# A change to a kernel

A Trainium2 kernel in raw Bass. Each change is traced through the code before it is run; then its result is given, and at the end why.

## The kernel

This version passes the check below. Parts that the changes do not touch are left out, as marked.

~~~python
from contextlib import ExitStack
import concourse.bass as bass
import numpy as np
from concourse import mybir
F32 = mybir.dt.float32
F32R = mybir.dt.float32r
I32 = mybir.dt.int32
U8 = mybir.dt.uint8
ALU = mybir.AluOpType
ACT = mybir.ActivationFunctionType
AX_X = mybir.AxisListType.X
P = 128
BANK = 512
B, S, H = 32, 32, 512
TOK = B * S
TT = TOK // P
BT = P // S
KC = H // P
# ... lines 19 to 22 left out
D, HQ, HK = 128, 32, 8
REP = HQ // HK
QW = REP * D
WE = QW + 2 * D
QK = QW + D
PAGES, PS, NPP = 64, 32, 16
L = NPP * PS
KEYS = L + S
NCH = L // P
PPT = P // PS
QS = REP * S
PG = NPP + 1
# ... lines 35 to 39 left out
HALF = D // 2
# ... lines 41 to 46 left out
def f32(ap):
    return ap.bitcast(F32)
class Bench:
    def __init__(self, nc, ctx, prefix):
        self.nc, self.ctx, self.prefix = nc, ctx, prefix
    def sb(self, name, shape, dt=F32):
        return self.ctx.enter_context(self.nc.sbuf_tensor(f"{self.prefix}_{name}", shape, dt))
    def psum(self, name, shape):
        return self.ctx.enter_context(self.nc.psum_tensor(f"{self.prefix}_{name}", shape, F32))
    def sem(self, name):
        return self.ctx.enter_context(self.nc.semaphore(f"{self.prefix}_{name}"))
class Region:
    def __init__(self, nc, prefix, first, size):
        self.nc, self.prefix, self.at, self.end = nc, prefix, first, first + size
    def sb(self, name, shape, dt=F32):
        size = -(-4 * int(np.prod(shape[1:])) // 32) * 32
        assert self.at + size <= self.end, (name, self.at + size - self.end)
        tile = self.nc.alloc_sbuf_tensor_at(f"{self.prefix}_{name}", shape, dt, offset=self.at)
        self.at += size
        return tile
def three_pass(pe, out, w_hi, w_lo, x_hi, x_lo, first, last):
# ... lines 68 to 79 stand in the diff
        fetched = [w1n] + [Region(nc, "lay", at_w1 + i * 4 * KC * H, 4 * KC * H).sb(f"fetched{i}", [P, KC, H]) for i in range(2)]
        RING = len(fetched)
        w1_hi, w1_lo = w1[:, 0], w1[:, 1]
        at_a = nc.sbuf_base
# ... lines 84 to 86 left out
        after_a = Region(nc, "lay", at_a, nc.sbuf_base - at_a)
        low_t = after_a.sb("low_t", [P, TT, P])
        bw_t = after_a.sb("bw_t", [P, H])
        bw_n = m.sb("bw_n", [R, H])
        lab_i = m.sb("lab_i", [P, B], I32)
# ... lines 92 to 97 stand in the diff
        X_PARTS = 4
        W0_TILES = {"dve": range(0, TT // 2), "act": range(TT // 2, TT)}
        w2a = m.sb("w2a", [P, 2, BT, H])
        spare = spare_a[:, 0:2 * H], spare_b[:, 0:2 * H]
        picked = [[w2a[:, r, b] for b in range(BT)] for r in range(2)]
# ... lines 103 to 109 stand in the diff
        pos = m.sb("pos", [P, TT])
        angle = room[:, TT * P + 2 * H:TT * P + 3 * H].rearrange("p (t d) -> p t d", t=TT)
        turns, *trig = (w1n[:, i].rearrange("p (t d) -> p t d", t=TT) for i in range(3))
        nw, nw_neg = (w1n[:, 3, i * 2 * D:(i + 1) * 2 * D].rearrange("p (a d) -> p a d", a=2) for i in range(2))
        ps = [m.psum(f"ps{i}", [P, BANK]) for i in range(8)]
        written = m.sem("written")
        x_in = [m.sem(f"x_in{i}") for i in range(X_PARTS)]
        bw_in = m.sem("bw_in")
        w0_zero = m.sem("w0_zero")
        pads_zero = m.sem("pads_zero")
# ... lines 120 to 129 left out
        split_lo = m.sem("split_lo")
# ... lines 131 to 144 left out
        rope_no = m.sem("rope_no")
        prep = m.sem("prep")
# ... lines 147 to 152 stand in the diff
        for t in range(TT):
            uses += ([("L0", t + 1)] if t + 1 < TT else []) + [("x1T", t)]
        uses += [("low", t) for t in range(TT)]
        uses += [("lowT", t) for t in range(TT)]
        uses += [("L1", t) for t in range(TT)] + [("x2T", 0)]
        for t in range(TT):
            uses += ([("x2T", t + 1)] if t + 1 < TT else []) + [("L2", t)] + ([("x3T", t - 1)] if t else [])
        uses += [("x3T", TT - 1)]
        pos_of = {u: i for i, u in enumerate(uses)}
        splits = [u for u in uses if u[0] in ("x1T", "x3T")]
        split_no = {u: i + 1 for i, u in enumerate(splits)}
        def drained(u):
            kind, i = u
            if kind in ("L0", "L1", "L2"):
                return x_new, TT * int(kind[1]) + i + 1
            if u in split_no:
                return split_lo, split_no[u]
            return {"low": low_ready, "lowT": lowt_ready, "x2T": x2_turned}[kind], i + 1
# ... lines 171 to 195 left out
        def blocks_of(tiles, state):
            for i, s in enumerate(state):
                t, r = tiles[0] + i // BT, slice(i % BT * S, (i % BT + 1) * S)
                yield i // BT, i % BT == BT - 1, w0[r, t, r], w0_all[r, bass.ds(s, 1), :].rearrange("p a d -> p (a d)")
        with nc.Block() as block:
            @block.sync
            def _(sp):
                sp.dma_start(idx[:, 0, :], inp["itok_B_0_15"].rearrange("(a b) -> a b", a=1)).then_inc(idx_in, 16)
                sp.dma_start(idx[:, 1, :], inp["itok_B_3_7"].rearrange("(a b) -> a b", a=1)).then_inc(idx_in, 16)
                x_rows = inp["x"].rearrange("(t b) c h -> (b c) t h", b=BT)
                for i in range(X_PARTS):
                    part = slice(i * TT // X_PARTS, (i + 1) * TT // X_PARTS)
                    sp.dma_start(x[:, part], x_rows[:, part]).then_inc(x_in[i], 16)
                sp.dma_start(a_n[:], inp["lora_a_t"].rearrange("(k p) r -> p k r", p=P)).then_inc(a_in, 16)
                sp.dma_start(lab_i[:], inp["itok_B_0_2"].partition_broadcast(P)).then_inc(lab_in, 16)
                sp.dma_start(bw_n[:], inp["lora_b_t"]).then_inc(bw_in, 16)
# ... lines 212 to 218 stand in the diff
                sp.wait_ge(idx_in, 32)
                adapter = adapters(mybir.EngineType.SP, FETCHED)
                sp.wait_ge(tables_made, 8)
                fetch(0)
                sp.wait_ge(written, pos_of[("L1", TT - 1)] + 1)
                fetch(1)
                fetch(2)
                for t in range(TT):
                    sp.wait_ge(x_new, 2 * TT + t + 1)
# ... lines 228 to 235 stand in the diff
                g.memset(w0, 0.0).then_inc(w0_zero, 1)
                g.memset(ident[:], 0.0).then_inc(ident_made, 1)
                pool.wait_ge(ident_made, 1)
                g.affine_select(out=ident[:], in_=ident[:], compare_op=ALU.not_equal, fill=1.0, base=0,
# ... lines 240 to 247 left out
                g.tensor_tensor(a_lo[:], a_n[:], f32(a_hi[:]), ALU.subtract).then_inc(a_split, 1)
                pool.wait_ge(written, pos_of[("low", TT - 1)] + 1)
# ... lines 250 to 255 left out
                lo, hi = slice(0, HALF), slice(HALF, D)
                def table(i, half, values, weights):
                    w = weights.rearrange("p (a d) -> p a d", a=1).broadcast_to([P, TT, HALF])
                    g.tensor_tensor(tabs[:, i, :, half], values, w, ALU.mult).then_inc(tables_made, 1)
# ... lines 260 to 265 left out
            def _(pe):
                def end(u, ins):
                    ins.then_inc(written, 1)
                pe.wait_ge(ident_made, 2)
                for n, u in enumerate(uses):
                    kind, i = u
                    bank = ps[n % 8]
                    if n >= 8:
                        pe.wait_ge(*drained(uses[n - 8]))
# ... lines 275 to 280 left out
                    elif kind in ("x1T", "x2T", "x3T"):
                        pe.wait_ge(x_new, TT * (int(kind[1]) - 1) + i + 1)
# ... lines 283 to 285 left out
                    elif kind == "low":
                        if i == 0:
                            pe.wait_ge(a_split, 2)
                        pe.wait_ge(split_lo, split_no[("x1T", i)])
                        tok = slice(i * P, (i + 1) * P)
# ... lines 291 to 297 left out
                    elif kind == "L1":
                        pe.wait_ge(split_lo, split_no[("x1T", i)])
# ... lines 300 to 302 left out
                        tok = slice(i * P, (i + 1) * P)
                        for k in range(KC):
                            three_pass(pe, bank[:], xT_hi[:, k, tok], xT_lo[:, k, tok], w1_hi[:, k, :], w1_lo[:, k, :],
                                       k == 0, False)
                        end(u, pe.matmul(bank[:], low_t[:, i, :], bw_t[:], start=False, stop=True))
                    elif kind == "L2":
                        pe.wait_ge(x2_turned, i + 1)
                        pe.wait_ge(w2_fetched[i % RING], (i // RING + 1) * 16)
                        for k in range(KC):
# ... lines 312 to 314 left out
                            for b in range(BT):
                                r = slice(b * S, (b + 1) * S)
                                t = pe.matmul(bank[r, :], x2t[i % 2][:, k, r], weights_of(i, b, k), start=(k == 0), stop=(k == KC - 1))
# ... lines 318 to 323 stand in the diff
                act.wait_ge(idx_in, 32)
                state = states(mybir.EngineType.Activation, W0_TILES["act"])
                act.wait_ge(w0_zero, 1)
                act.wait_ge(w0_all_in, 16)
                for t, last, block_of_w0, weights in blocks_of(W0_TILES["act"], state):
                    placed = act.activation(block_of_w0, weights, ACT.Copy)
                    if last:
                        placed.then_inc(w0_placed["act"], 1)
                def pick(g):
                    t, k = divmod(g, KC)
                    if g >= SLOTS:
# ... lines 335 to 340 stand in the diff
                        act.wait_ge(written, i + 1)
                        if kind == "x3T" and j == 0:
                            act.wait_ge(written, pos_of[("L1", TT - 1)] + 1)
                        act.activation(xT_hi[:, :, j * P:(j + 1) * P], bank[:].rearrange("p (k t) -> p k t", k=KC),
                                       ACT.Copy).then_inc(split_hi, 1)
                    elif kind == "low" and j < KC:
                        if j == 0:
                            act.wait_ge(w1_in, 16)
                        act.activation(w1_hi[:, j, :], w1n[:, j, :], ACT.Copy).then_inc(w1_hi_done, 1)
                    elif kind == "low" and j == KC:
                        act.wait_ge(w1_lo_done, KC)
                        act.dma_start(inv[:], inp["rope_inv_freq"].partition_broadcast(P)).then_inc(rope_in, 16)
                        act.dma_start(len_i[:], inp["itok_B_207_1644"].partition_broadcast(P)).then_inc(rope_in, 16)
                        act.dma_start(nw[:, 0, :], inp["L3_cond_q_norm_w"].partition_broadcast(P)).then_inc(rope_in, 16)
                        act.dma_start(nw[:, 1, :], inp["L3_cond_k_norm_w"].partition_broadcast(P)).then_inc(rope_in, 16)
                    elif kind == "L1" and j == 0:
# ... lines 357 to 363 left out
                    elif kind == "x2T":
                        act.wait_ge(written, i + 1)
                        if j == 0:
                            act.wait_ge(lowt_ready, TT)
                        if j >= 2:
                            act.wait_ge(written, pos_of[("L2", j - 2)] + 1)
                        act.activation(x2t[j % 2], bank[:].rearrange("p (k t) -> p k t", k=KC), ACT.Copy).then_inc(x2_turned, 1)
# ... lines 371 to 376 stand in the diff
                n = [0]
                def link(ins):
# ... lines 379 to 381 left out
                def labels():
                    dve.wait_ge(lab_in, 16)
                    for b in range(BT):
                        r = slice(b * S, (b + 1) * S)
                        t = v.tensor_copy(lab[r, :], lab_i[r, :].rearrange("p (t b) -> p t b", b=BT)[:, :, b])
                    t.then_inc(lab_ready, 1)
                def angles():
# ... lines 389 to 392 left out
                    for b in range(BT):
                        r = slice(b * S, (b + 1) * S)
                        link(v.tensor_copy(pos[r, :], len_i[r, :].rearrange("p (t b) -> p t b", b=BT)[:, :, b]))
                    link(v.tensor_scalar(pos[:], pos[:], base[:, 0:1], None, ALU.add))
                    for t in range(TT):
                        v.tensor_scalar(angle[:, t, :], inv[:], pos[:, t:t + 1], None, ALU.mult)
# ... lines 399 to 401 left out
                def reduce(k, quarter, phase):
# ... lines 403 to 405 left out
                    link(v.tensor_scalar(turns, turns, MAGIC, None, ALU.subtract))
# ... lines 407 to 410 left out
                def pick(g):
                    t, k = divmod(g, KC)
                    if g >= SLOTS:
# ... lines 414 to 419 stand in the diff
                dve.wait_ge(w0_all_in, 16)
                for t, last, block_of_w0, weights in blocks_of(W0_TILES["dve"], state):
                    placed = v.tensor_copy(block_of_w0, weights)
                    if last:
                        placed.then_inc(w0_placed["dve"], 1)
                for i, u in enumerate(uses):
                    bank, kind, j = ps[i % 8], *u
# ... lines 427 to 436 left out
                    if kind == "L2" and j + 1 < TT:
                        for g in range(j * KC + SLOTS, (j + 1) * KC + SLOTS - 1):
# ... lines 439 to 444 stand in the diff
                            dve.wait_ge(x_in[j // (TT // X_PARTS)], 16)
                        if int(kind[1]):
                            dve.wait_ge(x_new, TT * int(kind[1]))
# ... lines 448 to 453 stand in the diff
                        v.tensor_tensor(xT_lo[:, :, t], bank[:].rearrange("p (k t) -> p k t", k=KC), f32(xT_hi[:, :, t]),
                                        ALU.subtract).then_inc(split_lo, 1)
                    elif kind == "low":
                        if j < KC:
                            dve.wait_ge(w1_hi_done, j + 1)
                            v.tensor_tensor(w1_lo[:, j, :], w1n[:, j, :], f32(w1_hi[:, j, :]), ALU.subtract).then_inc(w1_lo_done, 1)
                        dve.wait_ge(written, i + 1)
# ... lines 461 to 471 left out
                    elif kind == "lowT":
                        dve.wait_ge(written, i + 1)
# ... lines 474 to 485 left out
def load_value_page(eng, inp, tile, j, offset, sem):
    r = slice(j % PPT * PS, (j % PPT + 1) * PS)
    eng.dma_start(tile[r, j // PPT, :].bitcast(U8), page_at(inp["L3_cond_v_cache"], offset, PS)).then_inc(sem, 16)
def load_head(eng, inp, c, tile, sem):
    src = inp["wqkv_t"][bass.ds(c, 1)].rearrange("a (k p) e -> p (a k) e", p=P)
    eng.dma_start(tile, src).then_inc(sem, 16)
SL = 8
WO = 2 * 4 * (HQ // SL) * H
# ... lines 494 to 500 stand in the diff
    AHEAD = 4
# ... lines 502 to 505 left out
    with ExitStack() as ctx:
# ... lines 507 to 511 left out
        TABS = 4 * 4 * TT * D
        WT = 2 * 4 * KC * WE
        at_x, at_tabs = first, first + 2 * ROWS
        at_w1, at_w0 = at_tabs + TABS, at_tabs + TABS + WT
        at_wn1 = at_w0 + WT
# ... lines 517 to 526 stand in the diff
        tb = [work.sb(f"tb{i}", [P, QK]) for i in range(2)]
        qn = [work.sb(f"qn{i}", [P, QK]) for i in range(2)]
# ... lines 529 to 535 left out
        free = Region(nc, "att", at_free, first + size - at_free)
        kT = [kT0, free.sb("kT1", [P, PG, HK, PS])]
        q = [q0, free.sb("q1", [P, HK, QS])]
# ... lines 539 to 541 left out
        lens = free.sb("lens", [P, B])
# ... lines 543 to 560 left out
        inv = after_x.sb("inv", [P, B * HK])
# ... lines 562 to 567 left out
        WG = 2
# ... lines 569 to 575 left out
        o_n.append(by_batch(q0[:].rearrange("p h q -> p (h q)")))
        inv_rows.append(by_batch(q[1][:].rearrange("p h q -> p (h q)")))
        x3 = [q0[:].rearrange("p h q -> p (h q)")[:, i * H:(i + 1) * H] for i in range(2)]
        after_kT1 = Region(nc, "out", at_free, 4 * PG * HK * PS)
# ... lines 580 to 585 left out
        raw = [at_x, at_x + GROUP_BYTES, at_room_b, at_room_b + GROUP_BYTES, at_prob, at_wn1, at_masks, at_w1]
        wo = [Region(nc, "out", a, GROUP_BYTES).sb(f"wo{i}", [P, CS, H]) for i, a in enumerate(raw)]
        places = [at_w1 - GROUP_BYTES] + [at_work + i * GROUP_BYTES for i in range(3)]
        places += [raw[0], raw[1], at_w0, at_w0 + GROUP_BYTES]
        places += [raw[2], raw[3], at_w1 + GROUP_BYTES, at_w0 + 2 * GROUP_BYTES]
        places += [raw[4], raw[5], at_prob + GROUP_BYTES, at_prob + 2 * GROUP_BYTES]
        RAW_OF_PLACE = {4: 0, 5: 1, 8: 2, 9: 3, 12: 4, 13: 5}
        places = [Region(nc, "out", a, GROUP_BYTES) for a in places]
        wo_hi = [r.sb(f"wo_hi{g}", [P, WG, H], F32R) for g, r in enumerate(places)]
        wo_lo = [r.sb(f"wo_lo{g}", [P, WG, H], F32R) for g, r in enumerate(places)]
        pair = [m.psum(f"pair{i}", [P, 2 * BANK]) for i in range(3)]
        pps, ppt = pair[0:2], pair[2]
        pt_pair = m.psum("pt", [P, 2 * BANK])
        first_ps, *ps = (a[:].rearrange("p (a k) -> p a k", a=2) for a in (pt_pair, *pair[0:2]))
# ... lines 600 to 606 stand in the diff
        q_squared = m.sem("q_squared")
        squared = m.sem("squared")
# ... lines 609 to 612 left out
        normed = m.sem("normed")
        pool_step = m.sem("pool_step")
# ... lines 615 to 621 stand in the diff
        k_in = [m.sem(f"k_in{i}") for i in range(2)]
        q_in = [m.sem(f"q_in{i}") for i in range(2)]
# ... lines 624 to 631 left out
        padded = m.sem("padded")
# ... lines 633 to 666 left out
        P_UNROLL = 2 * TT
# ... lines 668 to 675 left out
        def loop(eng, body):
            last = HK // 2 - 1
# ... lines 678 to 713 left out
        def load_keys(eng, b, slot, pages):
            load_new_keys(eng, q_d, k_d, b, q[slot], kT[slot], q_in[slot], k_in[slot])
            for j, page in enumerate(pages):
# ... lines 717 to 727 left out
        with nc.Block() as block:
            @block.sync
# ... lines 730 to 744 stand in the diff
                        for i in range(NPP - ACT_PAGES):
                            load_value_page(sp, inp, vc[1], i, pages1[i], v_in[1])
                    sp.wait_ge(q_staged, n + 3)
                    tile = slice(t * BT, (t + 1) * BT)
# ... lines 749 to 769 left out
                for slot in range(2):
                    sp.sem_inc(o_stored[slot], 16)
# ... lines 772 to 801 left out
                def load_x3(t, s):
                    sp.dma_start(x3[s], x3_d[bass.ds(t, 1)].rearrange("a p h -> (a p) h")).then_inc(x3_in[s], 16)
# ... lines 804 to 811 left out
                sp.wait_ge(q_split, (B - 1) * HK)
                sp.wait_ge(k_split, (B - 1) * HK)
# ... lines 814 to 818 left out
                sp.wait_ge(q_split, B * HK)
                load_inv(0, 2)
                store_o(B - 2)
                sp.wait_ge(valued, (B - 1) * HK)
                load_wo(sp, inp, 2, wo[2], wo_in[2])
                load_wo(sp, inp, 3, wo[3], wo_in[3])
                sp.wait_ge(new_turned, B * HK // GROUP)
                load_wo(sp, inp, 4, wo[4], wo_in[4])
                sp.wait_ge(scored, B * HK)
                load_wo(sp, inp, 5, wo[5], wo_in[5])
                sp.wait_ge(o_lo_done, 1)
                sp.sem_inc(o_in[0], 16)
                sp.sem_inc(inv_in[0], 16)
# ... lines 832 to 836 left out
                sp.wait_ge(exped, B * HK)
                load_wo(sp, inp, 6, wo[6], wo_in[6])
                sp.wait_ge(valued, B * HK)
# ... lines 840 to 869 left out
                for slot in range(2):
                    sp.wait_ge(o_stored[slot], (B // 2 + 1) * 16)
# ... lines 872 to 880 left out
            def _(pool):
# ... lines 882 to 889 left out
                def body(it, j, tail):
                    n, s = it * P_UNROLL + j, j % 2
                    last = tail and j == P_UNROLL - 1
# ... lines 893 to 907 left out
                def split(j, n):
                    pool.wait_ge(k_hi_done, n + 1)
                    g.tensor_tensor(k_lo[j % SPLITS][:], kT[j // HK % 2][:, :, j % HK, :], f32(k_hi[j % SPLITS][:]),
                                    ALU.subtract).then_inc(k_split, 1)
                pool.wait_ge(k_split_first, BY_DVE)
                pool.sem_inc(k_split, BY_DVE)
# ... lines 914 to 927 left out
                def split_w_lo(c):
                    s = c * WG // CS
                    pool.wait_ge(w_hi, c + 1)
                    g.tensor_tensor(wo_lo[c][:], wo[s][:, c * WG % CS:c * WG % CS + WG, :], f32(wo_hi[c][:]), ALU.subtract).then_inc(w_lo_pool, 1)
# ... lines 932 to 939 left out
            def _(pe):
# ... lines 941 to 957 left out
                def turn_new(j, group, bank):
                    pe.wait_ge(gathered, group + 1)
                    pe.transpose(bank[:, 0:P], pn[j // GROUP % 2][:].rearrange("p h t -> p (h t)"), ident[:]).then_inc(new_turned, 1)
                def turn_inv(half, bank):
                    pe.wait_ge(inverted, (half + 1) * B // 2 + 1)
                    pe.transpose(bank[:, P:2 * P], inv[:, half * P:(half + 1) * P], ident[:]).then_inc(inv_turned, 1)
# ... lines 964 to 967 left out
                def values(j, n):
                    s, h = j // HK % 2, j % HK
                    cols = slice(h * D, (h + 1) * D)
                    o = o_of(j // GROUP)[:, j % GROUP // PAIR, j % PAIR, :]
                    pe.wait_ge(kept, n + 1)
                    for c in range(NCH):
                        pe.matmul(o, vc[s][:, c, cols], pT[j % 2][:, c, :], start=(c == 0 and j % PAIR == 0), stop=False)
                def new_values(j, group):
                    s, g = j // HK % 2, j // GROUP % 2
                    pe.wait_ge(new_kept, group + 1)
                    for half in range(GROUP // PAIR):
                        r, heads = slice(half * PAIR * S, (half + 1) * PAIR * S), slice(half * PAIR, (half + 1) * PAIR)
# ... lines 980 to 982 left out
                def multiply(j):
                    t, slot = j % TT, j // TT % 2
                    tok = slice(t * P, (t + 1) * P)
                    for out, cols in ((pps[j % 2][:, 0:QW], slice(0, QW)), (pps[j % 2][:, QW:WE], slice(QW, WE))):
                        for k in range(KC):
# ... lines 988 to 1002 stand in the diff
                    if not (tail and j >= P_UNROLL - 2):
                        pe.wait_ge(roped, n + 1)
                        pe.wait_ge(v_staged, n + 1)
                        if t == TT - 2:
                            pe.wait_ge(w_lo_done, (c + 2) * KC)
                        multiply(j + 2)
                    if tail and j == P_UNROLL - 3:
                        pe.wait_ge(padded, 3)
# ... lines 1011 to 1025 left out
                    for h in range(REP + 1):
                        o = ppt[:, h * P:(h + 1) * P]
                        last = pe.transpose(o, qn[j % 2][:, h * P:(h + 1) * P], ident[:])
                    last.then_inc(p_turned, 1)
# ... lines 1030 to 1070 left out
                def output(it, i, tail):
# ... lines 1072 to 1077 left out
                    for c in range(CQ):
                        w = q * CQ + c
                        last = three_pass(pe, py[t], o_hi[i % 2][:, c, :], o_lo[i % 2][:, c, :], wo_hi[w // WG][:, w % WG, :],
                                          wo_lo[w // WG][:, w % WG, :], w == 0, w == CH - 1)
                    last.then_inc(unit_done, 1)
# ... lines 1083 to 1088 left out
            def _(dve):
                v = nc.vector
                for a in (first_ps, *ps):
                    v.memset(a[:, 1, KB:KA], 0.0).then_inc(padded, 1)
                v.tensor_copy(lens[:], len_i[:]).then_inc(lens_ready, 1)
# ... lines 1094 to 1102 left out
                def split_q_hi(g, it, group):
# ... lines 1104 to 1107 left out
                    src, hi, lo = q_part(g, it)
                    v.tensor_copy(hi[:], src).then_inc(q_hi_done, 1)
                def split_q_lo(g, it, group):
                    dve.wait_ge(q_hi_done, group + 1)
                    src, hi, lo = q_part(g, it)
                    v.tensor_tensor(lo[:], src, f32(hi[:]), ALU.subtract).then_inc(q_split, GROUP)
                def minimum(j, n, b):
# ... lines 1115 to 1119 left out
                    dve.sem_inc(may_reduce, 1)
# ... lines 1121 to 1124 left out
                def invert(j, n, b):
                    s = j // HK % 2
                    dve.wait_ge(exped, n + 1)
                    v.reciprocal(inv[:, bass.ds(b * HK, HK)], total[s][:]).then_inc(inverted, 1)
                def keep(j, n):
                    dve.wait_ge(turned, n + 1)
                    v.tensor_copy(pT[j % 2][:], pt[bank_of(j)][:].rearrange("p (c q) -> p c q", c=NCH)).then_inc(kept, 1)
                def split_k_lo(n):
                    dve.wait_ge(k_hi_done, n + 1)
                    v.tensor_tensor(k_lo[n % SPLITS][:], kT[0][:, :, n, :], f32(k_hi[n % SPLITS][:]), ALU.subtract).then_inc(k_split_first, 1)
                def split_lo(k, slot, done):
                    dve.wait_ge(w_hi_done, done)
                    v.tensor_tensor(wt_lo[slot][:, k, :], wn[slot][:, k, :], f32(wt_hi[slot][:, k, :]),
                                    ALU.subtract).then_inc(w_lo_done, 1)
# ... lines 1139 to 1144 left out
                    for slot in range(2):
                        make_mask(slot, slot)
# ... lines 1147 to 1154 stand in the diff
                    t, s = j % TT, j % 2
                    dve.wait_ge(mm_done, n + 1)
                    if not isinstance(n, int) or n >= 2:
                        dve.wait_ge(normed, n - 1)
                    q = pps[s][:, 0:QW].rearrange("p (h d) -> p h d", h=REP)
                    a = ta[s][:, 0:QW].rearrange("p (h d) -> p h d", h=REP)
                    b = tb[s][:, 0:QW].rearrange("p (h d) -> p h d", h=REP)
                    lo, hi = slice(0, HALF), slice(HALF, D)
                    k = pps[s][:, QW:QK]
                    v.tensor_tensor(ta[s][:, QW:QK], k, ck[:, t, :], ALU.mult)
                    v.tensor_tensor(tb[s][:, QW:QW + HALF], k[:, hi], sn_k[:, t, lo], ALU.mult)
                    v.tensor_tensor(tb[s][:, QW + HALF:QK], k[:, lo], sn_k[:, t, hi], ALU.mult).then_inc(k_roped, 1)
                    dve.wait_ge(q_squared, n + 1)
                    v.tensor_tensor(a, q, cq[:, t:t + 1, :].broadcast_to([P, REP, D]), ALU.mult)
                    v.tensor_tensor(b[:, :, lo], q[:, :, hi], sn_q[:, t:t + 1, lo].broadcast_to([P, REP, HALF]), ALU.mult)
                    v.tensor_tensor(b[:, :, hi], q[:, :, lo], sn_q[:, t:t + 1, hi].broadcast_to([P, REP, HALF]), ALU.mult).then_inc(roped, 1)
# ... lines 1171 to 1206 left out
                def split_w_lo(c):
                    s = c * WG // CS
                    dve.wait_ge(w_hi, c + 1)
                    v.tensor_tensor(wo_lo[c][:], wo[s][:, c * WG % CS:c * WG % CS + WG, :], f32(wo_hi[c][:]), ALU.subtract).then_inc(w_lo, 1)
# ... lines 1211 to 1216 left out
                def output(it, i, peeled):
# ... lines 1218 to 1221 left out
                    hi = f32(o_hi[i % 2][:]).rearrange("p c (b t) -> p c b t", b=BT)
                    v.tensor_tensor(dst, src, hi, ALU.subtract).then_inc(o_lo_done, 1)
# ... lines 1224 to 1253 left out
                for j in range(UNROLL):
                    unit(B // 2 - 1, j, True)
# ... lines 1256 to 1269 left out
            def _(act):
                act.sem_inc(q_staged, 2)
# ... lines 1272 to 1280 stand in the diff
                        act.wait_ge(new_turned, group)
                    if h == 0 and (not isinstance(b, int) or b >= 2):
# ... lines 1283 to 1286 left out
                def keep_new(j, group):
                    act.wait_ge(zeroed, 2)
                    act.wait_ge(new_turned, group + 2)
                    for h in range(GROUP):
                        r = slice(h * S, (h + 1) * S)
                        a = act.activation(pnT[j // GROUP % 2][r, h, :], pt[new_bank_of(j)][r, 0:P], ACT.Copy)
                    a.then_inc(new_kept, 1)
                def keep_inv(half, j):
                    act.wait_ge(inv_turned, half + 1)
                    act.activation(invT[:, half, :], pt[new_bank_of(j)][:, P:2 * P], ACT.Copy).then_inc(inv_kept, 1)
# ... lines 1297 to 1299 left out
                def split_k(j, n, it):
# ... lines 1301 to 1304 left out
                    act.activation(k_hi[j % SPLITS][:], kT[j // HK % 2][:, :, j % HK, :], ACT.Copy).then_inc(k_hi_done, 1)
                def v_read(it, j):
                    return units_stored(it, j - 2)
                def squares(it, j, n):
                    act.wait_ge(mm_done, n + 1)
                    if not isinstance(n, int) or n >= 2:
                        act.wait_ge(p_reduced, n - 1)
                    act.activation(sq[j % 2][:, 0:QW], pps[j % 2][:, 0:QW], ACT.Square).then_inc(q_squared, 1)
                    act.wait_ge(k_roped, n + 1)
                    act.activation(sq[j % 2][:, QW:QK], pps[j % 2][:, QW:QK], ACT.Square).then_inc(squared, 1)
                    if not isinstance(n, int) or n >= 4:
                        act.wait_ge(stored[j % 2], v_read(it, j))
                    act.activation(vst[j % 4][:], pps[j % 2][:, QK:WE], ACT.Copy).then_inc(v_staged, 1)
                squares(0, 0, 0)
                squares(0, 1, 1)
                def body(it, j, tail):
                    n, c, t, slot = it * P_UNROLL + j, it * 2 + j // TT, j % TT, j // TT
                    if split_at(t, tail and slot == 1):
                        if t == 0:
                            act.wait_ge(w_in[1 - slot], (it + 1 + slot) * 16)
                        k = SPLIT_AT[t]
                        act.activation(wt_hi[1 - slot][:, k, :], wn[1 - slot][:, k, :], ACT.Copy).then_inc(w_hi_done, 1)
# ... lines 1327 to 1343 left out
                    act.activation(qst[j % 2][:, :, QS:ST], k_src, ACT.Copy).then_inc(q_staged, 1)
# ... lines 1345 to 1352 left out
                def split_w(c):
# ... lines 1354 to 1357 left out
                    if c == 6:
                        act.wait_ge(scored, B * HK)
                    if c == GROUPS - 1:
                        act.wait_ge(inv_stored, 32)
                    act.activation(wo_hi[c][:], wo[s][:, c * WG % CS:c * WG % CS + WG, :], ACT.Copy).then_inc(w_hi, 1)
                def output(it, i):
# ... lines 1364 to 1367 left out
                    if isinstance(u, int) and u == 0:
                        act.wait_ge(k_split, B * HK)
                    src = o_n[o_slot(it, i)].rearrange("p b (c t) -> p c b t", c=CQ)
                    dst = o_hi[i % 2][:].rearrange("p c (b t) -> p c b t", b=BT)
                    act.activation(dst, src, ACT.Copy).then_inc(o_hi_done, 1)
                def unit(it, j, tail):
# ... lines 1374 to 1395 left out
                    if j % GROUP == GROUP - 1:
# ... lines 1397 to 1400 left out
                        for half in range(GROUP // PAIR):
                            h = g % 2 * GROUP + half * PAIR
                            act.activation(ost[j // HK][:, h:h + PAIR, :], o_of(g)[:, half, :, :], ACT.Copy).then_inc(o_staged, 1)
# ... lines 1404 to 1417 left out
def program(nc, inp, out):
    x3_d = nc.dram_tensor("x3_scratch", [TT, P, H], F32).ap()
# ... lines 1420 to 1423 left out
    inv_d = nc.dram_tensor("inv_scratch", [B * HK, P], F32).ap()
    with ExitStack() as ctx:
        m = Bench(nc, ctx, "all")
        ident = m.sb("ident", [P, P])
        room_a = m.sb("room_a", [P, PG * HK * PS])
        at_room_b = nc.sbuf_base
        room_b = m.sb("room_b", [P, NCH * HK * D])
        x = room_a[:, 0:TT * H].rearrange("p (t h) -> p t h", t=TT)
        wn0 = room_b[:, 0:KC * WE].rearrange("p (k e) -> p k e", k=KC)
        kT0 = room_a[:].rearrange("p (j h t) -> p j h t", j=PG, h=HK)
        vc0 = room_b[:].rearrange("p (c x) -> p c x", c=NCH)
        q0 = m.sb("q0", [P, HK, QS])
        table = m.sb("table", [1, B * NPP], I32)
        len_i = m.sb("len_i", [P, B], I32)
        with ExitStack() as early:
            e = Bench(nc, early, "early")
            first = nc.sbuf_base
# ... lines 1441 to 1449 stand in the diff
          "L3_cond_Wo", "L3_cond_q_norm_w", "L3_cond_k_norm_w", "L3_cond_k_cache", "L3_cond_v_cache"]
def inverse_frequencies():
# ... lines 1452 to 1479 left out
~~~

## The check

Each version is built for the chip and then run in the instruction-level simulator with its race detector on. The run must end, and the outputs must be finite and agree with the reference within bounds. A version can fail by a data race, a semaphore race, a deadlock, NaN or inf, wrong values, a read of memory that it has not written, or a refusal by the build. The simulator fills memory that was never written with NaN and refuses most reads of bytes that still belong to an earlier tile.

## Change 1, to the kernel above

~~~diff
--- before.py
+++ after.py
@@ -68,12 +68,11 @@
     pe.matmul(out, w_lo, x_hi, start=first, stop=False)
     pe.matmul(out, w_hi, x_lo, start=False, stop=False)
     return pe.matmul(out, w_hi, x_hi, start=False, stop=last)
-def stage_layers(nc, inp, ident, xT_hi, xT_lo, tabs, len_i, x, spare_a, spare_b, wn0, w_in, x3_d):
+def stage_layers(nc, inp, ident, xT_hi, xT_lo, tabs, len_i, x, spare_a, spare_b, wn, w_in, wt_hi, wt_lo, table, ids_in, x3_d):
     with ExitStack() as ctx:
         m = Bench(nc, ctx, "lay")
         room = tabs[:].rearrange("p a t d -> p (a t d)")
         w0 = room[:, 3 * TT * P:].rearrange("p (t c) -> p t c", t=TT)
-        idx = m.sb("idx", [1, 2, B], I32)
         w1n = m.sb("w1n", [P, KC, H])
         at_w1 = nc.sbuf_base
         w1 = m.sb("w1", [P, 2, KC, H], F32R)
@@ -92,6 +91,9 @@
         lab = m.sb("lab", [P, TT])
         lab_of = m.sb("lab_of", [P, LR])
         low_own = [m.sb(f"low_own{i}", [P, LR]) for i in range(2)]
+        idx = m.sb("idx", [1, 2, B], I32)
+        inv = m.sb("inv", [P, HALF])
+        assert nc.sbuf_base >= at_a + 2 * 2 * 4 * WE
         low = m.sb("low", [P, TT, P])
         w2t = m.sb("w2t", [P, NE, KC, H])
         SLOTS = 3
@@ -103,7 +105,6 @@
         picked.append([x[:, i * H:(i + 1) * H] for x in spare for i in range(2)])
         w0_all = w2a[:, 0, 0].rearrange("p (s d) -> p s d", s=NS0)
         x2t = [low[:, i * KC:(i + 1) * KC, :] for i in range(2)]
-        inv = m.sb("inv", [P, HALF])
         pos_i = m.sb("pos_i", [P, 1], I32)
         row_i = m.sb("row_i", [P, 1], I32)
         base = m.sb("base", [P, 1])
@@ -147,6 +148,8 @@
         reduced = m.sem("reduced")
         trig_done = m.sem("trig_done")
         x3_out = m.sem("x3_out")
+        unit_hi_done = m.sem("unit_hi_done")
+        unit_lo_done = m.sem("unit_lo_done")
         tables_made = m.sem("tables_made")
         w2_fetched = [m.sem(f"w2_fetched{i}") for i in range(RING)]
         uses = [("L0", 0)]
@@ -212,7 +215,7 @@
                 sp.dma_start(w1n[:], inp["w1_t"].rearrange("(k p) o -> p k o", p=P)).then_inc(w1_in, 16)
                 for e in range(NE):
                     sp.dma_start(w2t[:, e], inp["w2_t"][e].rearrange("(k p) o -> p k o", p=P)).then_inc(w2_in, 16)
-                load_head(sp, inp, 0, wn0, w_in)
+                load_head(sp, inp, 0, wn[0], w_in[0])
                 def fetch(t):
                     a = adapter[t]
                     sp.dma_start(fetched[t % RING][:], inp["w2_t"][bass.ds(a, 1)].rearrange("a (k p) o -> p (a k) o", p=P)).then_inc(w2_fetched[t % RING], 16)
@@ -228,8 +231,10 @@
                     if t + RING < TT:
                         fetch(t + RING)
                     sp.dma_start(x3_d[t], x[:, t, :]).then_inc(x3_out, 16)
+                sp.dma_start(table[:], inp["itok_Bx16_0_63"].rearrange("(a b) j -> a (b j)", a=1)).then_inc(ids_in, 16)
+                load_head(sp, inp, 1, wn[1], w_in[1])
                 sp.wait_ge(x3_out, 16 * TT)
-                sp.wait_ge(w_in, 16)
+                sp.wait_ge(w_in[0], 16)
             @block.gpsimd
             def _(pool):
                 g = nc.gpsimd
@@ -318,6 +323,14 @@
                             if k < KC - 1:
                                 t.then_inc(step_used, 1)
                         end(u, t)
+                for n in range(2):
+                    pe.wait_ge(*drained(uses[len(uses) - 8 + n]))
+                pe.wait_ge(split_lo, split_no[("x3T", 0)])
+                for k in range(KC):
+                    pe.wait_ge(unit_lo_done, k + 1)
+                    for out, cols in ((ps[0][:, 0:QW], slice(0, QW)), (ps[1][:, 0:WE - QW], slice(QW, WE))):
+                        three_pass(pe, out, xT_hi[:, k, 0:P], xT_lo[:, k, 0:P], wt_hi[:, k, cols], wt_lo[:, k, cols],
+                                   k == 0, k == KC - 1)
             @block.scalar
             def _(act):
                 act.dma_start(w0_all, inp["w0_t"]).then_inc(w0_all_in, 16)
@@ -335,6 +348,8 @@
                         act.wait_ge(*multiplied(g - SLOTS))
                     for b in share_of(BY_ACT, g):
                         act.activation(picked[g % SLOTS][b], adapter_rows(t, b, k, adapter), ACT.Copy).then_inc(picked_act, 1)
+                def split_hi_of_head(k):
+                    act.activation(wt_hi[:, k, :], wn[0][:, k, :], ACT.Copy).then_inc(unit_hi_done, 1)
                 for i, u in enumerate(uses):
                     bank, kind, j = ps[i % 8], *u
                     if u in split_no:
@@ -371,6 +386,13 @@
                     elif kind == "L2":
                         for g in range(j * KC + SLOTS, min((j + 1) * KC + SLOTS, TT * KC)):
                             pick(g)
+                        if j == TT - 1:
+                            act.wait_ge(w_in[0], 16)
+                            split_hi_of_head(0)
+                            split_hi_of_head(1)
+                            act.wait_ge(written, pos_of[("L2", TT - 1)] + 1)
+                            split_hi_of_head(2)
+                            split_hi_of_head(3)
             @block.vector
             def _(dve):
                 v = nc.vector
@@ -414,6 +436,9 @@
                         dve.wait_ge(*multiplied(g - SLOTS))
                     for b in share_of(BY_DVE, g):
                         v.tensor_copy(picked[g % SLOTS][b], adapter_rows(t, b, k, adapter)).then_inc(picked_dve, 1)
+                def split_lo_of_head(k):
+                    dve.wait_ge(unit_hi_done, k + 1)
+                    v.tensor_tensor(wt_lo[:, k, :], wn[0][:, k, :], f32(wt_hi[:, k, :]), ALU.subtract).then_inc(unit_lo_done, 1)
                 dve.wait_ge(idx_in, 32)
                 state = states(mybir.EngineType.DVE, W0_TILES["dve"])
                 dve.wait_ge(w0_zero, 1)
@@ -439,6 +464,10 @@
                             pick(g)
                     elif kind == "L2":
                         pick(TT * KC - 1)
+                        split_lo_of_head(0)
+                    if u == ("x3T", TT - 1):
+                        split_lo_of_head(2)
+                        split_lo_of_head(3)
                     if kind in ("L0", "L1", "L2"):
                         dve.wait_ge(written, i + 1)
                         if kind == "L0" and j % (TT // X_PARTS) == 0:
@@ -448,6 +477,8 @@
                         v.tensor_tensor(x[:, j, :], x[:, j, :], bank[:], ALU.add).then_inc(x_new, 1)
                     if kind == "L2" and j + 1 < TT:
                         pick((j + 1) * KC + SLOTS - 1)
+                    elif kind == "L2":
+                        split_lo_of_head(1)
                     if u in split_no:
                         dve.wait_ge(split_hi, split_no[u])
                         t = slice(j * P, (j + 1) * P)
@@ -494,7 +525,7 @@
 def load_wo(eng, inp, s, tile, sem):
     w = HQ * D // SL
     eng.dma_start(tile[:], inp["wo_t"][s * w:(s + 1) * w].rearrange("(c p) o -> p c o", p=P)).then_inc(sem, 16)
-def stage_project_attend_output(nc, inp, ident, xT_hi, xT_lo, tabs, wn0, w_in0, table, len_i, q0, kT0, vc0, first, size, at_room_b,
+def stage_project_attend_output(nc, inp, ident, xT_hi, xT_lo, tabs, wn, w_in, wt_hi0, wt_lo0, table, ids_in, len_i, q0, kT0, vc0, first, size, at_room_b,
                          room_a, room_b, q_d, k_d, v_d, o_d, inv_d, x3_d, out_d):
     GROUP = 4
     UNROLL = 2 * HK
@@ -517,10 +548,8 @@
         at_work = at_wn1 + WT // 2
         WORK = 4 * 2 * 4 * QK + 2 * 4 * BT * ST + 4 * 4 * D + 8 * 32
         at_free = at_work + WORK
-        w1_at, w0_at = (Region(nc, "prj", a, WT) for a in (at_w1, at_w0))
-        wn = [wn0, Region(nc, "prj", at_wn1, WT // 2).sb("wn1", [P, KC, WE])]
-        wt_hi = [r.sb(f"wt_hi{i}", [P, KC, WE], F32R) for i, r in enumerate((w0_at, w1_at))]
-        wt_lo = [r.sb(f"wt_lo{i}", [P, KC, WE], F32R) for i, r in enumerate((w0_at, w1_at))]
+        w1_at = Region(nc, "prj", at_w1, WT)
+        wt_hi, wt_lo = ([first_head, w1_at.sb(f"wt_{part}1", [P, KC, WE], F32R)] for part, first_head in (("hi", wt_hi0), ("lo", wt_lo0)))
         work = Region(nc, "prj", at_work, WORK)
         sq = [work.sb(f"sq{i}", [P, QK]) for i in range(2)]
         ta = [work.sb(f"ta{i}", [P, QK]) for i in range(2)]
@@ -600,7 +629,6 @@
         pt = [pt_pair[:, i * BANK:(i + 1) * BANK] for i in range(2)]
         py = [pair[i][:, 0:BANK] for i in range(2)]
         po = pair[2][:].rearrange("p (a g h q) -> p a g h q", a=GROUP // PAIR, g=2, h=PAIR)
-        w_in = [w_in0, m.sem("w_in1")]
         w_hi_done = m.sem("w_hi_done")
         w_lo_done = m.sem("w_lo_done")
         mm_done = m.sem("mm_done")
@@ -615,7 +643,6 @@
         last_added = m.sem("last_added")
         p_turned = m.sem("p_turned")
         q_staged = m.sem("q_staged")
-        ids_in = m.sem("ids_in")
         offsets_made = m.sem("offsets_made")
         stored = [m.sem(f"stored{i}") for i in range(2)]
         lens_ready = m.sem("lens_ready")
@@ -730,15 +757,13 @@
             def _(sp):
                 for s in range(2):
                     sp.sem_inc(stored[s], STORED_AT_FIRST)
-                sp.dma_start(table[:], inp["itok_Bx16_0_63"].rearrange("(a b) j -> a (b j)", a=1)).then_inc(ids_in, 16)
-                load_head(sp, inp, 1, wn[1][:], w_in[1])
                 sp.wait_ge(offsets_made, 1)
                 def body(it, j, tail):
                     n, c, t, slot = it * P_UNROLL + j, it * 2 + j // TT, j % TT, j // TT
                     if t == 0 and not tail:
                         sp.wait_ge(w_hi_done, (c + 1) * KC)
                         sp.wait_ge(w_lo_done, (c + 1) * KC)
-                        load_head(sp, inp, c + 2, wn[slot][:], w_in[slot])
+                        load_head(sp, inp, c + 2, wn[slot], w_in[slot])
                     last_head = tail and slot == 1
                     if last_head and t == TT - 2:
                         sp.wait_ge(mm_done, UNITS)
@@ -988,15 +1013,7 @@
                             last = three_pass(pe, out, xT_hi[:, k, tok], xT_lo[:, k, tok], wt_hi[slot][:, k, cols],
                                               wt_lo[slot][:, k, cols], k == 0, k == KC - 1)
                     last.then_inc(mm_done, 1)
-                def multiply_first():
-                    tok = slice(0, P)
-                    for k in range(KC):
-                        pe.wait_ge(w_lo_done, k + 1)
-                        for out, cols in ((pps[0][:, 0:QW], slice(0, QW)), (pps[0][:, QW:WE], slice(QW, WE))):
-                            last = three_pass(pe, out, xT_hi[:, k, tok], xT_lo[:, k, tok], wt_hi[0][:, k, cols],
-                                              wt_lo[0][:, k, cols], k == 0, k == KC - 1)
-                    last.then_inc(mm_done, 1)
-                multiply_first()
+                pe.sem_inc(mm_done, 1)
                 multiply(1)
                 def body(it, j, tail):
                     n, c, t, slot = it * P_UNROLL + j, it * 2 + j // TT, j % TT, j // TT
@@ -1147,8 +1164,7 @@
                 def first_queries(group):
                     split_q_hi(group, 0, group)
                     split_q_lo(group, 0, group)
-                for k in range(KC):
-                    split_lo(k, 0, k + 1)
+                dve.sem_inc(w_lo_done, KC)
                 dve.wait_ge(ids_in, 16)
                 v.tensor_scalar(table[:], table[:], float(PAGE_BYTES), None, ALU.mult).then_inc(offsets_made, 1)
                 def rope(j, n):
@@ -1272,9 +1288,7 @@
                 act.sem_inc(o_staged, 2)
                 act.sem_inc(new_turned, 1)
                 act.sem_inc(inverted, 1)
-                act.wait_ge(w_in[0], 16)
-                for k in range(KC):
-                    act.activation(wt_hi[0][:, k, :], wn[0][:, k, :], ACT.Copy).then_inc(w_hi_done, 1)
+                act.sem_inc(w_hi_done, KC)
                 def exps(j, n, b, group):
                     s, h = j // HK % 2, j % HK
                     if j % GROUP == 0 and (not isinstance(group, int) or group >= 2):
@@ -1441,9 +1455,14 @@
             xT_hi = e.sb("xT_hi", [P, KC, TOK], F32R)
             xT_lo = e.sb("xT_lo", [P, KC, TOK], F32R)
             tabs = e.sb("tabs", [P, 4, TT, D])
-            w_in = e.sem("w_in")
-            stage_layers(nc, inp, ident, xT_hi, xT_lo, tabs, len_i, x, q0[:].rearrange("p h q -> p (h q)"), room_b[:, KC * WE:], wn0, w_in, x3_d)
-            stage_project_attend_output(nc, inp, ident, xT_hi, xT_lo, tabs, wn0, w_in, table, len_i, q0, kT0, vc0, first, nc.sbuf_usable_end - first, at_room_b,
+            w_in = [e.sem(f"w_in{i}") for i in range(2)]
+            ids_in = e.sem("ids_in")
+            at_wt0 = nc.sbuf_base + 2 * 4 * KC * WE
+            wt0 = Region(nc, "early", at_wt0, 2 * 4 * KC * WE).sb("wt0", [P, KC, 2, WE], F32R)
+            wt_hi, wt_lo = wt0[:, :, 0, :], wt0[:, :, 1, :]
+            wn = [wn0, Region(nc, "early", at_wt0 + 2 * 4 * KC * WE, 4 * KC * WE).sb("wn1", [P, KC, WE])[:]]
+            stage_layers(nc, inp, ident, xT_hi, xT_lo, tabs, len_i, x, q0[:].rearrange("p h q -> p (h q)"), room_b[:, KC * WE:], wn, w_in, wt_hi, wt_lo, table, ids_in, x3_d)
+            stage_project_attend_output(nc, inp, ident, xT_hi, xT_lo, tabs, wn, w_in, wt_hi, wt_lo, table, ids_in, len_i, q0, kT0, vc0, first, nc.sbuf_usable_end - first, at_room_b,
                                  room_a, room_b, q_d, k_d, v_d, o_d, inv_d, x3_d, out.rearrange("(t b) s h -> t (b s) h", b=BT))
 INPUTS = ["x", "itok_B_0_15", "itok_B_0_2", "itok_B_3_7", "itok_Bx16_0_63", "itok_B_207_1644", "L0_cond_weights",
           "L1_cond_W", "L1_cond_lora_A", "L1_cond_lora_B_w", "L2_cond_weight", "L3_cond_Wq", "L3_cond_Wk", "L3_cond_Wv",
~~~

### Trace

1. The hunks, in order.
- `stage_layers` takes `wn`, `w_in`, `wt_hi`, `wt_lo`, `table` and `ids_in`. `idx` and `inv` move to just before a new assert on `nc.sbuf_base`.
- Semaphores `unit_hi_done` and `unit_lo_done` are added.
- SP loads head 0 into `wn[0]`, and later `table` and head 1.
- PE multiplies head 0, tile 0 into `ps[0]` and `ps[1]` after its loop.
- ACT and DVE split head 0 inside the last L2 and x3T uses.
- Stage 2 takes wt slot 0 from outside and loses its own `w_in`, `ids_in` and two loads.
- PE loses `multiply_first` and does `pe.sem_inc(mm_done, 1)`. DVE and ACT replace the head-0 splits with `sem_inc` by KC.
- `program` builds `wt0` and `wn1` by address.

2. Addresses. QW = 512 and WE = 768, so WT = 2*4*4*768 = 24576. Let A be `nc.sbuf_base` after `tabs`. `wt0` is at A+24576 with 24576 bytes, and `wn1` is at A+49152 with 12288 bytes. In stage 2, `at_w1` = A if ROWS is 16384, so `at_w0` = A+24576 and `at_wn1` = A+49152. The places agree. Slot 1's hi and lo take 12288 each from `w1_at`, which holds 24576.

3. Does `wt0` land on live layer tiles? `w1n` takes A..A+8192 and `w1` A+8192..A+24576, so `at_a` = A+24576. Each k of `wt0` takes 2*4*768 = 6144 bytes, so k = 0 and 1 cover `at_a`..`at_a`+12288. The assert demands exactly that `low` starts beyond. The sizes R and LR are left out, so the assert's value cannot be formed; it guards the layout and is taken as holding. Under k = 0, 1 lie the `a` tiles, `low_t`, `bw_t`, `bw_n`, `lab*`, `low_own`, `idx` and `inv`.

4. When does ACT first write there? At L2 j = 7 it runs pick(31), which waits on `multiplied(28)`, and then `w_in[0]` >= 16. The L1 readers of `low_t` and `bw_t` are then finished on PE. `inv` feeds `angles`, whose results reach the tables; SP waits `tables_made` 8 before `fetch(0)`, which L2 0 needs. `idx` is read into registers before the work that leads here. The old tiles are dead.

5. k = 2, 3 fall on `low` (which holds `x2t`) and on `w2t`. ACT waits `written >= pos_of[("L2", 7)] + 1` first, so the matmuls on `x2t` and all picks that PE consumed are over. DVE writes the lo parts only after `unit_hi_done`. Closed by that wait.

6. Head 1 goes to A+49152 after SP has waited `x_new` 24. That increment follows the last L2 matmul, so the `w2t` or picked tiles there have no reader left. ACT in stage 2 waits `w_in[1]` at 16 before its first read, and DVE waits `ids_in` before scaling `table`.

7. Could the new waits form a cycle? DVE at L2 7 runs pick(31), then waits `unit_hi_done` 1. ACT reaches that after its own pick(31) without needing DVE's head split. PE gets both picks and finishes L2 7. DVE then adds and splits lo 1. ACT passes `written`, copies 2 and 3, and goes on to x3T 6. At x3T 7 DVE finds `unit_hi_done` = 4 coming. No cycle.

8. PE's banks in stage 1. `uses` has 8+8+8+8+8+1+23 = 64 entries, so entries 56 and 57 (L2 5 and x3T 4) last used banks 0 and 1. `drained` gives `x_new` 22 and that x3T's `split_lo`, which itself follows `split_hi`. `split_no[("x3T", 0)]` guards tokens 0..127. Each bank has one open accumulation group, k = 0 starting it. Stage 2's `pair[0]` is the first two-bank tensor, so `pps[0][:, 0:512]` matches bank 0 and `[:, 512:768]` bank 1.

9. The last stage-1 matmul carries no increment, and `sem_inc(mm_done, 1)` stands in stage 2. Does it cover the data? The block boundary lies between, on which the older code also relied for `xT_lo` of x3T 7. That order is accepted. `w_hi_done` and `w_lo_done` become 4 from the engines that later raise them, so the (c+1)*KC counts still fit.

10. Now the waits that left with `multiply_first`. It had `pe.wait_ge(w_lo_done, k + 1)`. The DVE program starts with
`for a in (first_ps, *ps): v.memset(a[:, 1, KB:KA], 0.0).then_inc(padded, 1)`,
where `ps` is `pair[0:2]` seen as two banks. Before the change DVE raised `w_lo_done` only in `split_lo`, after those memsets on its FIFO queue. PE's first wait thus ordered every PE write in stage 2 behind all three memsets.

11. After the change PE prints `pe.sem_inc(mm_done, 1)` and then `multiply(1)`. With j = 1, `multiply` writes `pps[1][:, 0:512]` (bank 2), then `pps[1][:, 512:768]` (bank 3), 12 matmuls each. It has no wait of its own. The third DVE memset writes `pair[1]` bank 3, columns KB:KA, on the same partitions. Does anything printed order the two? `pe.wait_ge(padded, 3)` stands only at `tail and j == P_UNROLL - 3`, far later. `roped` and `v_staged` are waited on only after `multiply(1)`. The DVE-side `sem_inc(w_lo_done, KC)` is not waited on by PE before it. Lines 941 to 957 are left out and not guessed at.

12. Is it a conflict if the columns are disjoint? The pad must survive the projection, so KB is probably at least 256 and no byte is shared. The Trainium skill's PSUM page states that TensorE and VectorE on one bank and quadrant collide even at disjoint columns, and that the guard must go by bank. In likely timing the small memset ends before PE has streamed the 12 matmuls of bank 2, so an actual overlap is unlikely, but nothing enforces it.

13. Neighbours. ACT's `squares(0, 0, 0)` reads bank 0 at once, while the second memset writes bank 1; its later reads of bank 1 follow `k_roped` from DVE. DVE's own reads are by the engine that wrote the pads, and the bank rule is between two engines. No second conflict.

14. Weighing. The overlays, counts and wait graph hold as far as printed. The one order lost is between DVE's pad memset of `pair[1]` bank 3 and PE's `multiply(1)`. A detector that goes by ordering should report it as a PSUM bank conflict; one that goes by simulated time may let it through. The forecast is a data race, with moderate confidence.

Verdict before the run: it fails with a data race (chance of passing: 42 in 100).

### Result

The version read memory that it had not written, or went out of bounds.

~~~text
RuntimeError: Attempt to read data for psum tensor pa_pair0 (id: 9) accessed memory that's potentially conflicting with
  - lay_ps0 (line 55, 
~~~

## Trying a fix

The message says that a read through `pa_pair0` met bytes still belonging to `lay_ps0`. The change moves head 0's first product into `stage_layers`, where `three_pass` writes it through `ps[0]` and `ps[1]`. It also deletes `multiply_first`, which wrote `pps[0]`. ACT's `squares(0, 0, 0)` and DVE's rope still read it through `pps[0]`, that is `pair[0]`, a new tensor over the same banks. Step 8 matches addresses, but ownership does not pass by address. The repair must supply one tensor that lives through both stages: `program` allocates `pair0`, its halves become banks 0 and 1 of the layers, and stage 2 takes it as `pair[0]`. `wt0`, `wn1` and `table` are already shared. Steps 10 and 11's lost order is a similar loss at `multiply(1)`, and a `padded` wait restores it.

~~~diff
--- before.py
+++ after.py
@@ -69,5 +69,5 @@
     pe.matmul(out, w_hi, x_lo, start=False, stop=False)
     return pe.matmul(out, w_hi, x_hi, start=False, stop=last)
-def stage_layers(nc, inp, ident, xT_hi, xT_lo, tabs, len_i, x, spare_a, spare_b, wn, w_in, wt_hi, wt_lo, table, ids_in, x3_d):
+def stage_layers(nc, inp, ident, xT_hi, xT_lo, tabs, len_i, x, spare_a, spare_b, wn, w_in, wt_hi, wt_lo, table, ids_in, x3_d, pair0):
     with ExitStack() as ctx:
         m = Bench(nc, ctx, "lay")
@@ -113,5 +113,5 @@
         turns, *trig = (w1n[:, i].rearrange("p (t d) -> p t d", t=TT) for i in range(3))
         nw, nw_neg = (w1n[:, 3, i * 2 * D:(i + 1) * 2 * D].rearrange("p (a d) -> p a d", a=2) for i in range(2))
-        ps = [m.psum(f"ps{i}", [P, BANK]) for i in range(8)]
+        ps = [pair0[:, i * BANK:(i + 1) * BANK] for i in range(2)] + [m.psum(f"ps{i}", [P, BANK]) for i in range(2, 8)]
         written = m.sem("written")
         x_in = [m.sem(f"x_in{i}") for i in range(X_PARTS)]
@@ -527,5 +527,5 @@
     eng.dma_start(tile[:], inp["wo_t"][s * w:(s + 1) * w].rearrange("(c p) o -> p c o", p=P)).then_inc(sem, 16)
 def stage_project_attend_output(nc, inp, ident, xT_hi, xT_lo, tabs, wn, w_in, wt_hi0, wt_lo0, table, ids_in, len_i, q0, kT0, vc0, first, size, at_room_b,
-                         room_a, room_b, q_d, k_d, v_d, o_d, inv_d, x3_d, out_d):
+                         room_a, room_b, q_d, k_d, v_d, o_d, inv_d, x3_d, out_d, pair0):
     GROUP = 4
     UNROLL = 2 * HK
@@ -623,5 +623,5 @@
         wo_hi = [r.sb(f"wo_hi{g}", [P, WG, H], F32R) for g, r in enumerate(places)]
         wo_lo = [r.sb(f"wo_lo{g}", [P, WG, H], F32R) for g, r in enumerate(places)]
-        pair = [m.psum(f"pair{i}", [P, 2 * BANK]) for i in range(3)]
+        pair = [pair0] + [m.psum(f"pair{i}", [P, 2 * BANK]) for i in range(1, 3)]
         pps, ppt = pair[0:2], pair[2]
         pt_pair = m.psum("pt", [P, 2 * BANK])
@@ -1015,4 +1015,5 @@
                     last.then_inc(mm_done, 1)
                 pe.sem_inc(mm_done, 1)
+                pe.wait_ge(padded, 3)
                 multiply(1)
                 def body(it, j, tail):
@@ -1458,11 +1459,12 @@
             w_in = [e.sem(f"w_in{i}") for i in range(2)]
             ids_in = e.sem("ids_in")
+            pair0 = e.psum("pair0", [P, 2 * BANK])
             at_wt0 = nc.sbuf_base + 2 * 4 * KC * WE
             wt0 = Region(nc, "early", at_wt0, 2 * 4 * KC * WE).sb("wt0", [P, KC, 2, WE], F32R)
             wt_hi, wt_lo = wt0[:, :, 0, :], wt0[:, :, 1, :]
             wn = [wn0, Region(nc, "early", at_wt0 + 2 * 4 * KC * WE, 4 * KC * WE).sb("wn1", [P, KC, WE])[:]]
-            stage_layers(nc, inp, ident, xT_hi, xT_lo, tabs, len_i, x, q0[:].rearrange("p h q -> p (h q)"), room_b[:, KC * WE:], wn, w_in, wt_hi, wt_lo, table, ids_in, x3_d)
+            stage_layers(nc, inp, ident, xT_hi, xT_lo, tabs, len_i, x, q0[:].rearrange("p h q -> p (h q)"), room_b[:, KC * WE:], wn, w_in, wt_hi, wt_lo, table, ids_in, x3_d, pair0)
             stage_project_attend_output(nc, inp, ident, xT_hi, xT_lo, tabs, wn, w_in, wt_hi, wt_lo, table, ids_in, len_i, q0, kT0, vc0, first, nc.sbuf_usable_end - first, at_room_b,
-                                 room_a, room_b, q_d, k_d, v_d, o_d, inv_d, x3_d, out.rearrange("(t b) s h -> t (b s) h", b=BT))
+                                 room_a, room_b, q_d, k_d, v_d, o_d, inv_d, x3_d, out.rearrange("(t b) s h -> t (b s) h", b=BT), pair0)
 INPUTS = ["x", "itok_B_0_15", "itok_B_0_2", "itok_B_3_7", "itok_Bx16_0_63", "itok_B_207_1644", "L0_cond_weights",
           "L1_cond_W", "L1_cond_lora_A", "L1_cond_lora_B_w", "L2_cond_weight", "L3_cond_Wq", "L3_cond_Wk", "L3_cond_Wv",
~~~

Writer and readers now name one tensor, so the ownership refusal should go. PSUM stays at eight banks: two shared plus six in either stage. The `padded` wait cannot block, since DVE's three memsets wait on nothing. The risks are left-out lines that need a tensor handle rather than a slice for `bank`, and a later fault in the moved loads or the overlaid head tiles that the refusal hid. Both look modest, so a pass is likely. Chance of passing: 79 in 100.

The patched version passed the check.

The run confirms that one tensor across both stages ends the refused read, and the patched version was not run on a chip. Sharing `pair0` satisfies the ownership rule and changes no matmul or reader. The `padded` wait cures the order lost at `multiply(1)`, but no run tested it alone. It gives up only the freedom of `multiply(1)` to start before the three memsets; head 0's early product stays.

## Why change 1 failed

The deciding rule is in the stated check: bytes belong to the tile that last wrote them, whatever the address. Before the change `multiply_first` wrote and stage 2 read through the same `pair[0]`, so the products never crossed from one allocation to another.

On a chip the reported read alone would find the right data: same banks, and by the Trainium skill's "PSUM — Partial Sum Buffer" the data belongs to physical PSUM (not run). So the sharing of the tensor cures ownership for the checker and changes no byte the hardware sees.

The trace in hindsight. Step 8 is where it went wrong. It reasoned "`pps[0][:, 0:512]` matches bank 0 and `[:, 512:768]` bank 1" and stopped at the address, assuming that equal banks make one tensor. `wt0` and `wn1` were placed once and passed to both stages; the PSUM tiles were not. Step 13 then passed the read of bank 0 in `squares(0, 0, 0)`, looking for bank conflicts alone. Step 14 therefore counted the lost memset order as the one fault and forecast a data race, while the run ended on the refused read.

Steps 10 to 12 named a second fault, the lost order between the memset of `pair[1]` and `multiply(1)`. The patched version adds `pe.wait_ge(padded, 3)` there, so it does not have this fault. No run shows whether the race detector would have reported it. On a chip the PSUM page makes such an overlap a collision even at disjoint columns. The recounted 64 uses, entries 56 and 57, and `x_new` 22 are right.

To carry over. When a change moves a producer into an earlier stage while its reader stays in a later one, check that both use the same allocated tensor, in SBUF or PSUM, as well as the same address. When an instruction is removed together with its wait, also list what that wait ordered for the instructions after it.
